# A change to a kernel

A Trainium2 kernel in raw Bass. Each change is traced through the code before it is run; then its result is given, and at the end why.

## The inputs

From the reference program:

~~~python
kernel_name = 'mk_decoder_preln_d1_seqx_r4_9b3c09'
~~~

The reference program's inputs, by name, type and shape:

~~~text
x: float32 [8, 512, 256]
ctx_768: float32 [8, 1601, 192]
mask_BxS2_bk0: bool [8, 1601]
L0_attn_Wq: float32 [256, 256]
L0_attn_bq: float32 [256]
L0_attn_Wk: float32 [256, 256]
L0_attn_bk: float32 [256]
L0_attn_Wv: float32 [256, 256]
L0_attn_bv: float32 [256]
L0_attn_Wm: float32 [256, 256]
L0_attn_bm: float32 [256]
L0_xattn_ln_x_g: float32 [192]
L0_xattn_ln_x_b: float32 [192]
L0_xattn_ln_l_g: float32 [256]
L0_xattn_ln_l_b: float32 [256]
L0_xattn_qn_g: float32 [64]
L0_xattn_kn_g: float32 [64]
L0_xattn_Wq: float32 [256, 256]
L0_xattn_Wkv: float32 [512, 192]
L0_xattn_Wlkv: float32 [512, 256]
L0_xattn_Wo: float32 [256, 256]
L0_xattn_bo: float32 [256]
L0_ffn_w_router: float32 [256, 8]
L0_ffn_w1: float32 [8, 256, 1024]
L0_ffn_b1: float32 [8, 1024]
L0_ffn_w2: float32 [8, 1024, 256]
L0_ffn_b2: float32 [8, 256]
~~~

## The kernel

This version passes the check below. Parts that the changes do not touch are left out, as marked.

~~~python
from contextlib import ExitStack
import concourse.bass as bass
from concourse import mybir
ALU = mybir.AluOpType
ACT = mybir.ActivationFunctionType
F32 = mybir.dt.float32
BF16 = mybir.dt.bfloat16
U32 = mybir.dt.uint32
U8 = mybir.dt.uint8
AX = mybir.AxisListType
ds = bass.ds
P = 128
B, S, D = 8, 512, 256
C = D // P
T = S // P
H, HS = 16, 16
SC, DC = 1601, 192
CT = -(-SC // P)
SCP = CT * P
KT = CT + T
XH, XD = 4, 64
E, HID, CAP = 8, 1024, 768
ST = CAP // P
# ... lines 24 to 26 left out
HEADROOM = 70.0
FAR = 1.0e6
Q_PARTS = [0, 0, 0, 1, 1, 2]
K_PARTS = [0, 1, 2, 0, 1, 0]
# ... lines 31 to 37 stand in the diff
NXU = XH * KT
NSU = H // 2 * 5
AHEAD = 3
HEAD_ROWS = 32
HEADS_UP = P // HEAD_ROWS
NG, NS = 2, 4
NPS, NPX = 10, 5
def steps(kind):
# ... lines 46 to 55 stand in the diff
        if u + AHEAD < NXU:
# ... lines 57 to 63 stand in the diff
        put(SCORES_AT + i * SCORES_PACE, "s_scores", i)
    for p in range(H // 2):
        put(SCORES_AT + (5 * p + 4) * SCORES_PACE + SUMS_LAG, "s_sums", p)
    for k in range(H // HEADS_UP):
        put(SCORES_AT + (10 * k + 9) * SCORES_PACE + SUMS_LAG + HEAD_LAG, "s_head", k)
    for h in range(XH):
# ... lines 70 to 83 stand in the diff
def placed(banks):
    after, total = {}, {}
    for kind in (FIRST, BOTH, LAST):
        n, after[kind] = 0, {}
        for step in steps(kind):
            n += banks.get(step[0], 0)
            after[kind][step] = n
        total[kind] = n
    return after, total
class Section:
    def __init__(self, kind, turn):
        self.kind, self.turn = kind, turn
        self.s = (turn, 1 if kind == BOTH else 0)
        self.x = (turn, 0)
        self.steps = steps(kind)
def sections(engine):
    yield Section(FIRST, 0)
    with engine.Fori(0, B - 1) as turn:
        yield Section(BOTH, turn)
# ... lines 103 to 106 left out
class Count:
    def __init__(self, sem, per, before=0):
        self.sem, self.per, self.before = sem, per, before
    def at(self, turn, k):
        return turn * self.per + (self.before + k)
    def of(self, element, k):
        turn, plus = element
        return turn * self.per + (self.before + plus * self.per + k)
class Tally:
    def __init__(self, sem, total):
        self.sem, self.total = sem, total
    def at(self, sec, k):
        if sec.kind == FIRST:
            return k
        return sec.turn * self.total[BOTH] + (self.total[FIRST] + k)
# ... lines 122 to 135 left out
def attention_and_routing(nc, a, kept, scratch):
    with ExitStack() as ctx:
        sb = lambda n, s, d=F32: ctx.enter_context(nc.sbuf_tensor(n, s, d))
        sem = lambda n: ctx.enter_context(nc.semaphore(n))
# ... lines 140 to 143 left out
        before = sb("before", [P, P])
        ones = sb("ones", [P, P])
        halves = sb("halves", [P, 2])
        minus_half = sb("minus_half", [P, KT * XH])
        eps = sb("eps", [P, T])
        rank = sb("rank", [P, T, E])
        w_self = {n: sb("w_" + n, [P, C, D]) for n in ("Wq", "Wk", "Wv", "Wm")}
        b_self = {n: sb("b_" + n, [P, C]) for n in ("bq", "bk")}
        spread = {n: sb("s_" + n, [P, D]) for n in ("bv", "bm", "bo")}
        xwqT = sb("xwqT", [P, C, D])
        xwoT = sb("xwoT", [P, C, D])
        xwlT = sb("xwlT", [P, C, 2 * D])
        xwcT = sb("xwcT", [P, C, 2 * D])
        router = sb("router", [P, C, E])
# ... lines 158 to 163 left out
        mask8 = sb("mask8", [B * CT, P], U8)
        maskf = sb("maskf", [B * CT, P])
        hide = sb("hide", [P, B * CT])
        ctx_bias = sb("ctx_bias", [P, B * CT])
        xs = sb("xs", [P, T, D])
        xx = sb("xx", [P, T, D])
        xn_s, xn_x = sb("xn_s", [P, T, D]), sb("xn_x", [P, T, D])
        xnT_s, xnT_x = sb("xnT_s", [P, C, S]), sb("xnT_x", [P, C, S])
        at_s, at_x = sb("at_s", [P, T, D]), sb("at_x", [P, T, D])
        stats = sb("stats", [P, CT, 6])
        tiles_of = {"s": T, "l": T, "c": CT, "r": T}
# ... lines 175 to 177 left out
        inv2 = sb("inv2", [P, T])
        stack = [sb("q_stack", [P, H, S], BF16), sb("k_stack", [P, H, S], BF16)]
        v_self = sb("v_self", [P, T, H, HEAD_ROWS])
# ... lines 181 to 189 stand in the diff
        key_bias = sb("key_bias", [P, KT])
        nmax_pad = sb("nmax", [P, P])
        nmax = nmax_pad[:, 0:H * T].rearrange("p (h t) -> p h t", h=H)
# ... lines 193 to 198 stand in the diff
        part_flat = pr_flat[:, 2 * C * S:].bitcast(BF16)
        part = [part_flat[:, i * 3 * C * S:(i + 1) * 3 * C * S].rearrange("p (j c s) -> p j c s", j=3, c=C)
                for i in range(2)]
# ... lines 202 to 204 left out
        qz = sb("qz", [P, XH, S])
        q_ss = sb("q_ss", [P, T * XH])
        q_inv = sb("q_inv", [P, T * XH])
        carry = sb("carry", [P, E])
        r = {n: sb("r_" + n, [P, T, E]) for n in ("lg", "ex", "pr", "eq", "oh0", "oh1", "m", "pos", "t")}
# ... lines 210 to 218 left out
        TOOK, n_products = placed(PRODUCTS)
        SCORED, n_scores = placed(SCORES)
        sems = {n: sem(n) for n in (
            "weights_loaded", "raw_loaded", "constants_made", "weight_turned", "weight_copied", "setup_step",
            "slots_cleared", "tables_made", "halves_made")}
        g_ready, g_taken = Tally(sem("product_ready"), n_products), Tally(sem("product_taken"), n_products)
        s_ready, s_done = Tally(sem("scores_ready"), n_scores), Tally(sem("exps_done"), n_scores)
        v_step = Tally(sem("vector_step"), {k: sum(DVE_STEPS[x] for x in st) for k, st in STAGES.items()})
        C_ = lambda n, per, before=0: Count(sem(n), per, before)
        x_in, c_in = C_("x_loaded", 16), C_("context_loaded", 32)
        normed = {n: C_(f"normed_{n}", 1) for n in tiles_of}
# ... lines 230 to 236 stand in the diff
        stored = C_("parts_stored", 6 * 16)
        stacked = C_("parts_stacked", 2 * NPART * 16)
        max_out, max_in = C_("maxima_stored", 16), C_("maxima_placed", 16)
        used = {"s": C_("self_probs_used", H // 2), "x": C_("cross_probs_used", NXU)}
        o_taken = {"s": C_("self_sums_taken", H // 4), "x": C_("cross_sums_taken", XH)}
        kb_ready = C_("key_bias_ready", 1)
        sq_ready = C_("key_squares_made", C)
        q_normed = C_("queries_normed", 1)
        x2_out = C_("residual_stored", 16, 1)
        ex_ready = C_("logit_exps_ready", 1)
        hot_ready = C_("choices_ready", 1)
        p_step = C_("pool_step", POOL_STEPS)
        slots_ready, scattered = C_("slots_ready", 2), C_("rows_scattered", 2 * T * 16)
        rows_free = C_("rows_free", 1, 1)
# ... lines 251 to 260 left out
        for i, n in enumerate(("g", "b")):
# ... lines 262 to 265 left out
        for i, n in enumerate(("qn_g", "kn_g")):
# ... lines 267 to 270 left out
        for b in range(B):
            m = a["mask_BxS2_bk0"][b, :]
            LOADS.append((mask8[b * CT:b * CT + full, :], m[0:full * P].rearrange("(t p) -> t p", p=P)))
            LOADS.append((mask8[b * CT + full:b * CT + full + 1, 0:left],
                          m[full * P:SC].rearrange("(a p) -> a p", a=1)))
        TURNED = [("Wq", 2, D, xwqT), ("Wo", 2, D, xwoT), ("Wlkv", 4, D, xwlT), ("Wkv", 4, DC, xwcT)]
        chunks = lambda w: [(k, min(P, w - k * P)) for k in range(-(-w // P))]
        @block.sync
        def _(sp):
            sp.wait_ge(sems["constants_made"], 4)
            for dst, src in LOADS:
                sp.dma_start(dst, src, allow_slow_non_contiguous=True).then_inc(sems["weights_loaded"], 16)
            for i, (n, t, w, _) in enumerate(TURNED):
                if i:
                    sp.wait_ge(sems["weight_turned"], C * i)
                sp.dma_start(raw[:, 0:t, 0:w], a["L0_xattn_" + n].rearrange("(t p) n -> p t n", p=P)
                             ).then_inc(sems["raw_loaded"], 16)
            for sec in sections(sp):
                for name, i in sec.steps:
                    if name == "load":
                        if sec.kind == BOTH:
                            sp.wait_ge(xx_made.sem, xx_made.of(sec.x, 1))
# ... lines 293 to 300 stand in the diff
                                     .rearrange("a p d -> (a p) d")).then_inc(c_in.sem, 16)
                    elif name == "s_parts" and i == 1:
                        for j in range(3):
                            for qk_ in range(2):
                                if j < 2:
                                    sp.wait_ge(rounded.sem, rounded.of(sec.s, 2 * j + qk_ + 1))
                                else:
                                    sp.wait_ge(rested.sem, rested.of(sec.s, 2 + qk_ + 1))
                                sp.dma_start(scratch["parts"][qk_, j, :, :].rearrange("(c p) s -> p c s", p=P),
                                             part[qk_][:, j, :, :]).then_inc(stored.sem, 16)
                        sp.wait_ge(stored.sem, stored.of(sec.s, 6 * 16))
                        for qk_, order in enumerate((Q_PARTS, K_PARTS)):
                            for j, p in enumerate(order):
                                sp.dma_start(stack[qk_][j * HS:(j + 1) * HS, :, :],
                                             scratch["parts"][qk_, p, :, :].rearrange("(h d) s -> d h s", d=HS)
                                             ).then_inc(stacked.sem, 16)
                    elif name == "s_maxT":
                        sp.wait_ge(g_taken.sem, g_taken.at(sec, TOOK[sec.kind][name, i]))
                        sp.dma_start(scratch["maxima"], nmaxT[:]).then_inc(max_out.sem, 16)
                        sp.wait_ge(max_out.sem, max_out.of(sec.s, 16))
                        sp.dma_start(stack[0][MAXROW:MAXROW + 1, :, :], scratch["maxima"]
                                     .rearrange("(a h t) p -> a h (t p)", a=1, h=H)).then_inc(max_in.sem, 16)
                    elif name == "r_stats":
                        sp.wait_ge(g_taken.sem, g_taken.at(sec, TOOK[sec.kind]["x_out", 0]))
                        sp.dma_start(scratch["resid"][rows(sec.x), :, :].rearrange("a (t p) d -> p (a t) d", p=P),
                                     xx[:]).then_inc(x2_out.sem, 16)
            sp.wait_ge(x2_out.sem, x2_out.at(B, 0))
        @block.gpsimd
        def _(pool):
            made = sems["constants_made"]
# ... lines 331 to 343 left out
            nc.gpsimd.memset(minus_half[:], -0.5).then_inc(made, 1)
# ... lines 345 to 351 left out
            for e in range(E):
                nc.gpsimd.memset(rank[:, :, e], float(E - e)).then_inc(made, 1)
            pool.wait_ge(made, 21 + E)
# ... lines 355 to 359 left out
            nc.gpsimd.memset(tick[:, 0:1], 0.0).then_inc(x2_out.sem, 1)
            for sec in sections(pool):
                n, ticks = [0], [1]
# ... lines 363 to 374 stand in the diff
                    for t in range(T):
                        add = nc.gpsimd.tensor_tensor(dst[:, t, :], src[:, t, :], spread[bias][:], ALU.add)
                    add.then_inc(done.sem, 1)
# ... lines 378 to 385 stand in the diff
                        step(nc.gpsimd.tensor_tensor(inv2[:], inv2[:], mv["l"][:, :, 1], ALU.mult))
# ... lines 387 to 394 stand in the diff
                        biased(xx, xs, "bo", xx_made)
                    elif name == "s_norm":
                        power("s")
                    elif name == "s_T":
                        pool.wait_ge(normed["s"].sem, normed["s"].of(sec.s, 1))
                        biased(xs, xs, "bm", xs_biased)
                    elif name == "l_qT":
# ... lines 402 to 410 stand in the diff
                        pool.wait_ge(slots_ready.sem, slots_ready.of(sec.x, 2))
                        held()
                        for t in range(T):
                            for k in range(2):
                                nc.gpsimd.indirect_dma_start(
                                    scratch["expert_in"], bass.IndirectOffsetOnAxis(slot[k][:, t:t + 1], 0),
                                    at_x[:, t, :], None, bounds_check=E * CAP - 1, oob_is_err=False
                                    ).then_inc(scattered.sem, 16)
                        pool.wait_ge(scattered.sem, scattered.of(sec.x, 2 * T * 16))
                        held()
                        nc.gpsimd.memset(tick[:, 0:1], 0.0).then_inc(rows_free.sem, 1)
# ... lines 422 to 429 stand in the diff
            for s in range(E * CAP // (P * T)):
                act.dma_start(scratch["expert_in"][s * P * T:(s + 1) * P * T, :]
                              .rearrange("(t p) d -> p t d", p=P), xn_x[:]).then_inc(sems["slots_cleared"], 16)
            for sec in sections(act):
                if sec.kind != FIRST:
                    act.wait_ge(g_taken.sem, g_taken.at(sec, 0))
                took = TOOK[sec.kind]
                for name, i in sec.steps:
                    k = SCORED[sec.kind][name, i]
                    if name == "s_q":
                        act.wait_ge(g_taken.sem, g_taken.at(sec, took[name, i]))
                        nc.scalar.activation(part[i][:, 0], qk[i], ACT.Copy).then_inc(rounded.sem, 1)
                    elif name == "s_rest":
                        act.wait_ge(rested.sem, rested.of(sec.s, i + 1))
                        nc.scalar.activation(part[i][:, 1], rest[i], ACT.Copy).then_inc(rounded.sem, 1)
                    elif name == "l_ss":
# ... lines 446 to 452 stand in the diff
                    elif name == "s_scores":
                        act.wait_ge(s_ready.sem, s_ready.at(sec, k))
                        if i >= NPS:
                            act.wait_ge(used["s"].sem, used["s"].of(sec.s, (i - NPS) // 5 + 1))
                        nc.scalar.activation(pr_s[:, i % NPS, :], SX(k - 1), ACT.Exp).then_inc(s_done.sem, 1)
                    elif name == "x_scores":
                        act.wait_ge(s_ready.sem, s_ready.at(sec, k))
# ... lines 460 to 466 stand in the diff
                        nc.scalar.activation(pr_x[:, i % NPX, :], SX(k - 1), ACT.Exp, bias=bias,
                                             scale=k_inv[:, j * XH + h:j * XH + h + 1]).then_inc(s_done.sem, 1)
                    elif name == "r_logits":
                        act.wait_ge(g_taken.sem, g_taken.at(sec, took[name, i]))
                        nc.scalar.activation(r["ex"][:], r["lg"][:], ACT.Exp).then_inc(ex_ready.sem, 1)
        @block.tensor
        def _(pe):
            mm, turn = nc.tensor.matmul, nc.tensor.transpose
            pe.wait_ge(sems["constants_made"], MADE)
            k = 0
            for i, (_, t, w, dst) in enumerate(TURNED):
                pe.wait_ge(sems["raw_loaded"], 16 * (i + 1))
                for ch, cw in chunks(w):
                    if k >= 4:
                        pe.wait_ge(sems["weight_copied"], k - 3)
                    for j in range(t):
                        last = turn(SX(k)[0:cw, j * P:(j + 1) * P], raw[:, j, ch * P:ch * P + cw], ident[:])
                    last.then_inc(sems["weight_turned"], 1)
                    k += 1
            pe.wait_ge(sems["setup_step"], 1)
            pe.wait_ge(sems["weight_copied"], k - 3)
            turn(SX(k)[:, 0:B * CT], maskf[:], ident[0:B * CT, 0:B * CT]).then_inc(sems["weight_turned"], 1)
            pe.wait_ge(sems["tables_made"], 1)
            pe.wait_ge(sems["weights_loaded"], 16 * len(LOADS))
            for sec in sections(pe):
                g, s = [0], [0]
                took = TOOK[sec.kind]
# ... lines 494 to 503 left out
                def whole(*step):
                    pe.wait_ge(g_taken.sem, g_taken.at(sec, took[step]))
                def turned(src, tiles, width=D):
                    for ch, cw in chunks(width):
                        for t0 in range(0, tiles, 4):
# ... lines 509 to 512 left out
                            last.then_inc(g_ready.sem, 1)
                def to_features(w, col, src, width, n, contract=D):
                    for t0 in range(0, n, 512):
# ... lines 516 to 520 left out
                        last.then_inc(g_ready.sem, 1)
                def to_tokens(w, col, src, tiles, contract=D):
                    for t0 in range(0, tiles, 2):
# ... lines 524 to 528 left out
                        last.then_inc(g_ready.sem, 1)
# ... lines 530 to 541 left out
                for name, i in sec.steps:
                    if name == "s_T":
                        pe.wait_ge(normed["s"].sem, normed["s"].of(sec.s, 1))
# ... lines 545 to 552 left out
                    elif name == "s_max":
# ... lines 554 to 565 left out
                        last.then_inc(g_ready.sem, 1)
                    elif name == "s_maxT":
                        whole("s_max", NSU - 1)
                        turn(bank()[:, 0:P], nmax_pad[:], ident[:]).then_inc(g_ready.sem, 1)
# ... lines 570 to 583 left out
                    elif name == "s_sums":
                        if i % 2 == 0 and i:
                            pe.wait_ge(o_taken["s"].sem, o_taken["s"].of(sec.s, i // 2))
                        if i == 0:
                            whole("s_v", 0)
                        pe.wait_ge(s_done.sem, s_done.at(sec, SCORED[sec.kind]["s_scores", 5 * i + 4]))
                        for hh in range(2):
# ... lines 591 to 593 left out
                            for k, (u, col) in enumerate(lies):
# ... lines 595 to 598 left out
                    elif name == "s_head":
# ... lines 600 to 603 left out
                        last.then_inc(g_ready.sem, 1)
                    elif name == "s_outT":
                        whole("s_head", H // HEADS_UP - 1)
                        turned(at_s, T)
                    elif name == "s_out":
                        whole("s_outT", 0)
                        to_tokens(w_self["Wm"], 0, xnT_s, T)
                    elif name == "l_T":
# ... lines 612 to 629 stand in the diff
                        to_tokens(xwcT, D, cT, CT)
                    elif name == "l_qT":
                        pe.wait_ge(q_normed.sem, q_normed.of(sec.x, 1))
                        turned(at_x, T)
                    elif name == "l_ss":
                        dst = bank()
                        pe.wait_ge(sq_ready.sem, sq_ready.of(sec.x, i + 1))
                        for j in range(KT):
                            last = mm(dst[:, 2 * j:2 * j + 2], xk2[:, j * P:(j + 1) * P], halves[:],
                                      start=True, stop=True)
                        last.then_inc(g_ready.sem, 1)
                    elif name == "x_scores":
                        h, j = divmod(i, KT)
                        dst = sbank()
                        if i == 0:
                            whole("l_qT", 0)
                        mm(dst, xk[:, h // 2, j * P:(j + 1) * P], qz[:, h, :], start=True, stop=True
                           ).then_inc(s_ready.sem, 1)
                    elif name == "x_sums":
                        h, j = divmod(i, KT)
                        if j == 0 and h:
                            pe.wait_ge(o_taken["x"].sem, o_taken["x"].of(sec.x, h))
                        pe.wait_ge(s_done.sem, s_done.at(sec, SCORED[sec.kind]["x_scores", i]))
                        mm(O["x"][0:XD + 1, :], xv[:, j, h, :], pr_x[:, i % NPX, :], start=j == 0, stop=j == KT - 1
                           ).then_inc(used["x"].sem, 1)
                    elif name == "x_head":
# ... lines 656 to 659 left out
                        last.then_inc(g_ready.sem, 1)
                    elif name == "x_T":
                        whole("x_head", XH - 1)
                        turned(at_x, T)
                    elif name == "x_out":
                        whole("x_T", 0)
                        to_tokens(xwoT, 0, xnT_x, T)
                    elif name == "r_T":
                        pe.wait_ge(normed["r"].sem, normed["r"].of(sec.x, 1))
                        turned(at_x, T)
                    elif name == "r_logits":
                        whole("r_T", 0)
                        dst = bank()
                        for t in range(T):
                            for ch in range(C):
                                last = mm(dst[:, t * E:(t + 1) * E], xnT_x[:, ch, t * P:(t + 1) * P],
                                          router[:, ch, :], start=ch == 0, stop=ch == C - 1)
                        last.then_inc(g_ready.sem, 1)
                    elif name == "r_places":
                        dst = bank()
                        pe.wait_ge(hot_ready.sem, hot_ready.of(sec.x, 1))
                        for t in range(T + 1):
                            for u in range(min(t + 1, T)):
                                last = mm(dst[:, t * E:(t + 1) * E], before[:] if u == t else ones[:],
                                          r["m"][:, u, :], start=u == 0, stop=u == min(t, T - 1))
                        last.then_inc(g_ready.sem, 1)
                    assert g[0] == took[name, i] and s[0] == SCORED[sec.kind][name, i], (name, i, g, s)
        @block.vector
        def _(dve):
            V = nc.vector
            made = sems["setup_step"]
            dve.wait_ge(sems["constants_made"], MADE)
            dve.wait_ge(sems["weights_loaded"], 16 * len(LOADS))
            V.tensor_copy(maskf[:], mask8[:]).then_inc(made, 1)
            for h in range(2):
                V.memset(halves[h * XD:(h + 1) * XD, h:h + 1], 1.0).then_inc(sems["halves_made"], 1)
# ... lines 696 to 705 left out
            for _, t, w, dst in TURNED:
                for ch, cw in chunks(w):
                    dve.wait_ge(sems["weight_turned"], k + 1)
                    V.tensor_copy(dst[0:cw, ch, 0:t * P], SX(k)[0:cw, 0:t * P]).then_inc(sems["weight_copied"], 1)
                    k += 1
            dve.wait_ge(sems["weight_turned"], k + 1)
            V.tensor_scalar(hide[:], SX(k)[:, 0:B * CT], -1.0, -NEG, ALU.add, ALU.mult).then_inc(made, 1)
            dve.wait_ge(made, 7)
            dve.wait_ge(sems["halves_made"], 2)
            V.tensor_scalar(ctx_bias[:], hide[:], shift[:, 0:1], None, ALU.add).then_inc(sems["tables_made"], 1)
            dve.wait_ge(sems["tables_made"], 1)
            for sec in sections(dve):
                g, n = [0], [0]
                def took():
                    g[0] += 1
                    dve.wait_ge(g_ready.sem, g_ready.at(sec, g[0]))
# ... lines 722 to 726 left out
                def variances(k, src, column):
# ... lines 728 to 730 left out
                    V.memset(vtick[:, column:column + 1], 0.0)
                    for t in range(tiles_of[k]):
                        last = V.bn_aggr(mv[k][:, t, :], stats[:, t, :])
# ... lines 734 to 740 stand in the diff
                    last.then_inc(normed[k].sem, 1)
                def copied(dst, tiles=T, width=D, gain=None):
                    for ch, cw in chunks(width):
                        for t0 in range(0, tiles, 4):
                            w = min(4, tiles - t0) * P
                            src, to = took()[0:cw, 0:w], dst[0:cw, ch, t0 * P:t0 * P + w]
# ... lines 747 to 752 left out
                def values(first, tiles):
                    for t0 in range(0, tiles, 2):
                        w = min(2, tiles - t0)
                        V.tensor_copy(xv[:, first + t0:first + t0 + w, :, 0:XD],
                                      took()[:, 0:w * D].rearrange("p (t h d) -> p t h d", t=w, h=XH)
# ... lines 758 to 764 left out
                def divided(stage, heads, width, dst):
                    sums = took().rearrange("p (t h d) -> p t h d", t=T, h=heads)
# ... lines 767 to 772 left out
                def add_residual(x):
                    for t0 in range(0, T, 2):
                        V.tensor_tensor(x[:, t0:t0 + 2, :], took().rearrange("p (t d) -> p t d", t=2),
# ... lines 776 to 779 left out
                for name, i in sec.steps:
# ... lines 781 to 791 left out
                    elif name == "s_rest":
                        dve.wait_ge(rounded.sem, rounded.of(sec.s, i + 1))
                        V.tensor_tensor(rest[i], qk[i], part[i][:, 0], ALU.subtract).then_inc(rested.sem, 1)
                    elif name == "s_parts":
                        dve.wait_ge(rounded.sem, rounded.of(sec.s, 2 + i + 1))
                        V.tensor_tensor(part[i][:, 2], rest[i], part[i][:, 1], ALU.subtract).then_inc(rested.sem, 1)
                    elif name == "s_v":
                        for t0 in range(0, T, 2):
                            src = took()
                            for t in range(t0, t0 + 2):
                                ins = V.tensor_tensor(
                                    v_self[:, t, :, 0:HS],
                                    src[:, (t - t0) * D:(t - t0 + 1) * D].rearrange("p (h d) -> p h d", h=H),
                                    spread["bv"][:].rearrange("p (h d) -> p h d", h=H), ALU.add)
                            ins.then_inc(g_taken.sem, 1)
                    elif name == "s_max":
                        pair_, u = divmod(i, 5)
                        src = took()
# ... lines 810 to 818 left out
                    elif name == "s_maxT":
                        V.tensor_copy(nmaxT[:], took()[0:H * T, 0:P]).then_inc(g_taken.sem, 1)
# ... lines 821 to 823 left out
                        divided("s", HEADS_UP, HS, at_s[:, :, i * HEADS_UP * HS:(i + 1) * HEADS_UP * HS])
                    elif name == "s_outT":
                        copied(xnT_s)
# ... lines 827 to 844 stand in the diff
                        for t0 in range(0, T, 2):
                            V.tensor_copy(at_x[:, t0:t0 + 2, :], took().rearrange("p (t d) -> p t d", t=2)
                                          ).then_inc(g_taken.sem, 1)
                        dve.wait_ge(g_taken.sem, g_taken.at(sec, g[0]))
                        step(V.tensor_tensor(xn_x[:], at_x[:], at_x[:], ALU.mult))
                        step(V.tensor_reduce(q_ss[:], xn_x[:].rearrange("p t (h d) -> p (t h) d", h=XH), AX.X,
# ... lines 851 to 853 left out
                    elif name == "l_k":
                        for oc in range(C):
                            V.tensor_copy(xk[:, oc, SCP:], took()).then_inc(g_taken.sem, 1)
                    elif name == "l_v":
                        values(CT, T)
                        dve.wait_ge(q_powered.sem, q_powered.of(sec.x, 1))
                        V.tensor_tensor(at_x[:].rearrange("p t (h d) -> p (t h) d", h=XH),
                                        at_x[:].rearrange("p t (h d) -> p (t h) d", h=XH),
                                        q_inv[:].unsqueeze(2).to_broadcast([P, T * XH, XD]), ALU.mult
                                        ).then_inc(q_normed.sem, 1)
                    elif name == "c_k":
                        for oc in range(C):
                            for t0 in range(0, SCP, 512):
                                w = min(512, SCP - t0)
                                V.tensor_copy(xk[:, oc, t0:t0 + w], took()[:, 0:w]).then_inc(g_taken.sem, 1)
                    elif name == "c_v":
                        values(0, CT)
                    elif name == "l_qT":
                        for ch in range(C):
                            src = took()
# ... lines 874 to 917 left out
                    elif name == "r_places":
# ... lines 919 to 921 left out
                        V.tensor_tensor(carry[:], src[:, T * E:(T + 1) * E], carry[:], ALU.add).then_inc(g_taken.sem, 1)
# ... lines 923 to 943 left out
def experts_and_combine(nc, a, kept, scratch, out):
    with ExitStack() as ctx:
        sb = lambda n, s, d=F32: ctx.enter_context(nc.sbuf_tensor(n, s, d))
        sem = lambda n: ctx.enter_context(nc.semaphore(n))
# ... lines 948 to 968 left out
        GX, GO, GA = 2 * C, ST // 2, HC * 2
        C_ = lambda n, per, before=0: Count(sem(n), per, before)
        loaded = [C_(f"weights_in_{i}", 4 * 16) for i in range(2)]
        g_ready, g_taken = C_("ffn_product_ready", 2 * (GX + GO)), C_("ffn_product_taken", 2 * (GX + GO), 1)
# ... lines 973 to 983 left out
        def _(sp):
            sp.dma_start(b1_rows[:], a["L0_ffn_b1"].rearrange("e (c p) -> (e c) p", p=P)).then_inc(b1_in, 16)
            with sp.Fori(0, E // 2) as i:
                for j in range(2):
                    e = 2 * i + j
                    sp.wait_ge(stored[j].sem, stored[j].at(i, 0))
# ... lines 990 to 998 left out
            with sp.Fori(0, B // 2) as i:
                for j in range(2):
                    sp.wait_ge(out_done[j].sem, out_done[j].at(i, 0))
# ... lines 1002 to 1004 left out
        def _(act):
            act.wait_ge(b1_turned, 1)
            nc.scalar.activation(b1T[:], A(0)[:, 0:E * HC], ACT.Copy).then_inc(b1_kept, 1)
# ... lines 1008 to 1023 left out
            for j in range(2):
                act.wait_ge(stored[j].sem, stored[j].at(E // 2, 0))
# ... lines 1026 to 1033 left out
        def _(pe):
            mm = nc.tensor.matmul
            pe.wait_ge(b1_in, 16)
            nc.tensor.transpose(A(0)[:, 0:E * HC], b1_rows[:], ident[0:E * HC, 0:E * HC]).then_inc(b1_turned, 1)
            pe.wait_ge(b1_kept, 1)
            with pe.Fori(0, E // 2) as i:
# ... lines 1040 to 1047 left out
                for j in range(2):
                    pe.wait_ge(loaded[j].sem, loaded[j].at(i, 4 * 16))
                    for ch in range(C):
                        for half in range(2):
# ... lines 1052 to 1055 left out
                            last.then_inc(g_ready.sem, 1)
# ... lines 1057 to 1065 left out
                    for t in range(ST):
# ... lines 1067 to 1073 left out
                        if t % 2:
                            last.then_inc(g_ready.sem, 1)
        @block.vector
        def _(dve):
            V = nc.vector
            with dve.Fori(0, E // 2) as i:
                g = [0]
                def took():
                    g[0] += 1
                    dve.wait_ge(g_ready.sem, g_ready.at(i, g[0]))
                    return G(g[0] - 1)
                for j in range(2):
# ... lines 1086 to 1091 left out
                    for t in range(0, ST, 2):
                        V.tensor_tensor(oe[j][:, t:t + 2, :], took().rearrange("p (t d) -> p t d", t=2),
                                        b2[j][:].unsqueeze(1).to_broadcast([P, 2, D]), ALU.add).then_inc(g_taken.sem, 1)
# ... lines 1095 to 1107 left out
        def _(pool):
            for i, x in enumerate((g_taken, h_done, *stored, added, *out_done)):
                nc.gpsimd.memset(tick[:, 2 + i:3 + i], 0.0).then_inc(x.sem, 1)
            for j in range(2):
                pool.wait_ge(stored[j].sem, stored[j].at(E // 2, 0))
            with pool.Fori(0, B // 2) as i:
                for j in range(2):
# ... lines 1115 to 1121 left out
                    for k in range(2):
                        for t in range(T):
                            nc.gpsimd.indirect_dma_start(
                                y[j][:, k, t, :], None, scratch["expert_out"],
                                bass.IndirectOffsetOnAxis(rows_at[j][:, k, t:t + 1], 0),
                                bounds_check=E * CAP - 1, oob_is_err=False).then_inc(gathered[j].sem, 16)
# ... lines 1128 to 1146 left out
~~~

## The check

Each version is built for the chip and then run in the instruction-level simulator with its race detector on. The run must end, and the outputs must be finite and agree with the reference within bounds. A version can fail by a data race, a semaphore race, a deadlock, NaN or inf, wrong values, a read of memory that it has not written, or a refusal by the build. The simulator fills memory that was never written with NaN and refuses most reads of bytes that still belong to an earlier tile.

## Change 1, to the kernel above

~~~diff
--- before.py
+++ after.py
@@ -31,7 +31,7 @@
 NPART = len(Q_PARTS)
 MAXROW = NPART * HS
 MADE = 35
-DVE_STEPS = {"s": 6, "x": 52}
+DVE_STEPS = {"s": 10, "x": 48}
 POOL_STEPS = 5
 FIRST, BOTH, LAST = "first", "both", "last"
 STAGES = {FIRST: "s", BOTH: "sx", LAST: "x"}
@@ -46,10 +46,9 @@
     plan = []
     def put(at_, name, i=0):
         plan.append((at_, name, i))
-    head_ = [("l_stats", 0), ("c_stats", 0), ("load", 0), ("l_norm", 0), ("l_T", 0), ("c_norm", 0), ("c_T", 0),
-             ("l_q", 0), ("s_stats", 0), ("s_norm", 0), ("l_k", 0), ("s_T", 0), ("s_q", 0), ("s_q", 1), ("l_v", 0),
-             ("s_rest", 0), ("s_rest", 1), ("c_k", 0), ("s_parts", 0), ("s_parts", 1), ("s_v", 0), ("l_qT", 0),
-             ("c_v", 0), ("l_ss", 0), ("s_max", 0), ("s_max", 1), ("s_max", 2), ("l_ss", 1)]
+    head_ = [("x_base", 0), ("load", 0), ("c_k", 0), ("l_T", 0), ("l_k", 0), ("s_stats", 0), ("l_q", 0), ("s_norm", 0),
+             ("l_ss", 0), ("s_T", 0), ("s_q", 0), ("s_q", 1), ("l_ss", 1), ("l_v", 0), ("s_rest", 0), ("s_rest", 1),
+             ("s_v", 0), ("s_parts", 0), ("s_parts", 1), ("l_qT", 0), ("c_v", 0)]
     for k, (name, i) in enumerate(head_):
         put(k - 100, name, i)
     for u in range(-AHEAD, NXU):
@@ -57,7 +56,9 @@
             put(u, "x_scores", u + AHEAD)
         if u >= 0:
             put(u + 0.1, "x_sums", u)
-    for i in range(3, NSU):
+    for k, name in enumerate(("sc_stats", "sc_norm", "sc_T")):
+        put(CONTEXT_AT + CONTEXT_PACE * k, name)
+    for i in range(NSU):
         put(MAX_AT + i * MAX_PACE, "s_max", i)
     put(MAX_AT + NSU * MAX_PACE, "s_maxT")
     for i in range(NSU):
@@ -70,14 +71,15 @@
         put((h + 1) * KT - 1 + HEAD_LAG, "x_head", h)
     for k, name in enumerate(("x_T", "x_out", "r_stats", "r_norm", "r_T", "r_logits", "r_best", "r_places")):
         put(NXU + 1 + TAIL_PACE * k, name)
-    put(200, "s_outT")
-    put(201, "s_out")
+    for k, name in enumerate(("s_outT", "s_out", "sl_stats", "sl_norm")):
+        put(200 + k, name)
     order = sorted(plan, key=lambda x: x[0])
     return [(name, i) for _, name, i in order if ("s" if name[0] == "s" or name == "load" else "x") in STAGES[kind]]
-MAX_AT, MAX_PACE = 0.5, 0.5
-SCORES_AT, SCORES_PACE, SUMS_LAG = 27.5, 1.25, 3.0
+CONTEXT_AT, CONTEXT_PACE = 1.2, 3.0
+MAX_AT, MAX_PACE = 6.5, 0.5
+SCORES_AT, SCORES_PACE, SUMS_LAG = 33.5, 1.2, 3.0
 HEAD_LAG, TAIL_PACE = 1.0, 1.5
-PRODUCTS = {"l_T": C, "c_T": C * -(-CT // 4), "l_q": T // 2, "l_k": C, "l_v": T // 2, "s_T": C, "s_q": C, "s_v": T // 2,
+PRODUCTS = {"l_T": C, "sc_T": C * -(-CT // 4), "l_q": T // 2, "l_k": C, "l_v": T // 2, "s_T": C, "s_q": C, "s_v": T // 2,
             "c_k": C * -(-SCP // 512), "l_qT": C, "c_v": -(-CT // 2), "l_ss": 1, "s_max": 1, "s_maxT": 1, "x_T": C, "s_head": 1, "x_head": 1,
             "x_out": T // 2, "r_T": C, "r_logits": 1, "r_places": 1, "s_outT": C, "s_out": T // 2}
 SCORES = {"x_scores": 1, "s_scores": 1}
@@ -181,9 +183,7 @@
         cb = sb("cb", [P, CT, D])
         cT = sb("cT", [P, C, SCP])
         xk = sb("xk", [P, C, KT * P])
-        cT_flat = cT[:].rearrange("p c s -> p (c s)")
-        raw = cT_flat[:, 0:4 * D].rearrange("p (t d) -> p t d", t=4)
-        xk2 = cT_flat[:, 0:KT * P]
+        raw = cT[:].rearrange("p c s -> p (c s)")[:, 0:4 * D].rearrange("p (t d) -> p t d", t=4)
         xv = sb("xv", [P, KT, XH, XD + 1])
         k_ss = sb("k_ss", [P, KT * XH])
         k_inv = sb("k_inv", [P, KT * XH])
@@ -193,6 +193,7 @@
         nmaxT = sb("nmaxT", [H * T, P], BF16)
         pr_s = sb("pr_s", [P, NPS, S])
         pr_x = sb("pr_x", [P, NPX, S])
+        xk2 = pr_x[:].rearrange("p n s -> p (n s)")[:, 0:KT * P]
         pr_flat = pr_s[:].rearrange("p n s -> p (n s)")
         pair = lambda x: x.rearrange("p (c s) -> p c s", c=C)
         qk = [pair(pr_flat[:, i * C * S:(i + 1) * C * S]) for i in range(2)]
@@ -230,7 +231,7 @@
         padded = {n: C_(f"variance_padded_{n}", 1) for n in tiles_of}
         powered = {n: C_(f"inverse_ready_{n}", 1) for n in tiles_of}
         q_padded, q_powered = C_("query_squares_ready", 1), C_("query_inverse_ready", 1)
-        k_powered = C_("key_inverse_ready", 1)
+        k_powered = C_("key_inverse_ready", C)
         xs_biased, xx_made = C_("self_bias_added", 1), C_("cross_bias_added", 1)
         rounded = C_("parts_rounded", 4)
         rested = C_("rests_made", 4)
@@ -293,8 +294,6 @@
                             sp.wait_ge(normed["l"].sem, normed["l"].of(sec.x, 1))
                         sp.dma_start(xs[:], a["x"][rows(sec.s), :, :].rearrange("a (t p) d -> p (a t) d", p=P)
                                      ).then_inc(x_in.sem, 16)
-                        if sec.kind == BOTH:
-                            sp.wait_ge(g_taken.sem, g_taken.at(sec, TOOK[BOTH]["c_T", 0]))
                         sp.dma_start(cb[:, 0:full, 0:DC], a["ctx_768"][rows(sec.s), 0:full * P, :]
                                      .rearrange("a (t p) d -> p (a t) d", p=P)).then_inc(c_in.sem, 16)
                         sp.dma_start(cb[0:left, full, 0:DC], a["ctx_768"][rows(sec.s), full * P:SC, :]
@@ -363,12 +362,12 @@
                 def step(ins):
                     n[0] += 1
                     ins.then_inc(p_step.sem, 1)
-                    pool.wait_ge(p_step.sem, p_step.of(sec.x, n[0]))
+                    pool.wait_ge(p_step.sem, p_step.of(sec.s, n[0]))
                 def held():
                     ticks[0] += 1
                     nc.gpsimd.tensor_tensor(tick[:, ticks[0]:ticks[0] + 1], ones[0:1, 0:1], ones[0:1, 0:1], ALU.add)
                 def power(k):
-                    pool.wait_ge(padded[k].sem, padded[k].of(sec.s if k == "s" else sec.x, 1))
+                    pool.wait_ge(padded[k].sem, padded[k].of(sec.x if k == "r" else sec.s, 1))
                     nc.gpsimd.tensor_tensor(inv[k][:], var[k][:], minus_half[:, 0:tiles_of[k]], ALU.pow
                                             ).then_inc(powered[k].sem, 1)
                 def biased(dst, src, bias, done):
@@ -378,8 +377,8 @@
                 if sec.kind != FIRST:
                     pool.wait_ge(g_taken.sem, g_taken.at(sec, 0))
                 for name, i in sec.steps:
-                    if name == "l_norm":
-                        pool.wait_ge(padded["l"].sem, padded["l"].of(sec.x, 1))
+                    if name == "sl_norm":
+                        pool.wait_ge(padded["l"].sem, padded["l"].of(sec.s, 1))
                         i1 = inv["l"][:]
                         step(nc.gpsimd.tensor_tensor(i1, var["l"][:], minus_half[:, 0:T], ALU.pow))
                         step(nc.gpsimd.tensor_tensor(inv2[:], i1, i1, ALU.mult))
@@ -387,8 +386,9 @@
                         step(nc.gpsimd.tensor_tensor(inv2[:], inv2[:], eps[:], ALU.add))
                         step(nc.gpsimd.tensor_tensor(inv2[:], inv2[:], minus_half[:, 0:T], ALU.pow))
                         nc.gpsimd.tensor_tensor(i1, i1, inv2[:], ALU.mult).then_inc(powered["l"].sem, 1)
-                    elif name == "c_norm":
+                    elif name == "sc_norm":
                         power("c")
+                    elif name == "x_base":
                         nc.gpsimd.tensor_copy(key_bias[:, 0:CT], ctx_bias[:, ds(sec.x[0] * CT, CT)]
                                               ).then_inc(kb_ready.sem, 1)
                         pool.wait_ge(x2_out.sem, x2_out.of(sec.x, 0))
@@ -402,9 +402,11 @@
                         pool.wait_ge(q_padded.sem, q_padded.of(sec.x, 1))
                         nc.gpsimd.tensor_tensor(q_inv[:], q_ss[:], minus_half[:, 0:T * XH], ALU.pow
                                                 ).then_inc(q_powered.sem, 1)
-                    elif name == "l_ss" and i == C - 1:
+                    elif name == "l_ss":
                         pool.wait_ge(g_taken.sem, g_taken.at(sec, TOOK[sec.kind][name, i]))
-                        nc.gpsimd.tensor_tensor(k_inv[:], k_ss[:], minus_half[:], ALU.pow).then_inc(k_powered.sem, 1)
+                        two = lambda x: x[:].rearrange("p (j h) -> p j h", h=XH)[:, :, 2 * i:2 * i + 2]
+                        nc.gpsimd.tensor_tensor(two(k_inv), two(k_ss), two(minus_half), ALU.pow
+                                                ).then_inc(k_powered.sem, 1)
                     elif name == "r_norm":
                         power("r")
                     elif name == "r_places":
@@ -422,8 +424,7 @@
                 if sec.kind == FIRST:
                     pool.wait_ge(sems["slots_cleared"], 16 * (E * CAP // (P * T)))
                     nc.gpsimd.memset(tick[:, 1:2], 0.0).then_inc(rows_free.sem, 1)
-                else:
-                    assert n[0] == p_step.per, n
+                assert n[0] == (p_step.per if "s" in STAGES[sec.kind] else 0), n
         @block.scalar
         def _(act):
             act.wait_ge(sems["constants_made"], 4)
@@ -446,7 +447,6 @@
                         if i == 0:
                             act.wait_ge(g_taken.sem, g_taken.at(sec, took["c_k", 0]))
                             act.wait_ge(g_taken.sem, g_taken.at(sec, took["l_k", 0]))
-                            act.wait_ge(g_ready.sem, g_ready.at(sec, took["c_v", 0]))
                         else:
                             act.wait_ge(g_ready.sem, g_ready.at(sec, took[name, i - 1]))
                         nc.scalar.activation(xk2, xk[:, i, :], ACT.Square).then_inc(sq_ready.sem, 1)
@@ -460,7 +460,9 @@
                         h, j = divmod(i, KT)
                         if i == 0:
                             act.wait_ge(kb_ready.sem, kb_ready.of(sec.x, 1))
-                            act.wait_ge(k_powered.sem, k_powered.of(sec.x, 1))
+                            act.wait_ge(g_ready.sem, g_ready.at(sec, took["l_ss", C - 1]))
+                        if i % (2 * KT) == 0:
+                            act.wait_ge(k_powered.sem, k_powered.of(sec.x, i // (2 * KT) + 1))
                         if i >= NPX:
                             act.wait_ge(used["x"].sem, used["x"].of(sec.x, i - NPX + 1))
                         bias = key_bias[:, j:j + 1] if j < CT else shift[:, 0:1]
@@ -612,18 +614,17 @@
                         pe.wait_ge(normed["l"].sem, normed["l"].of(sec.x, 1))
                         turned(xn_x, T)
                     elif name == "l_q":
-                        whole("l_T", 0)
                         to_tokens(xwqT, 0, xnT_x, T)
                     elif name == "l_k":
+                        whole("l_T", 0)
                         for oc in range(C):
                             to_features(xwlT, oc * P, xnT_x, P, S)
                     elif name == "l_v":
                         to_tokens(xwlT, D, xnT_x, T)
-                    elif name == "c_T":
-                        pe.wait_ge(normed["c"].sem, normed["c"].of(sec.x, 1))
+                    elif name == "sc_T":
+                        pe.wait_ge(normed["c"].sem, normed["c"].of(sec.s, 1))
                         turned(cb, CT)
                     elif name == "c_k":
-                        whole("c_T", 0)
                         for oc in range(C):
                             to_features(xwcT, oc * P, cT, P, SCP)
                     elif name == "c_v":
@@ -734,7 +735,7 @@
                     step(last)
                     V.tensor_scalar(var[k][:], mv[k][:, :, 1], EPS, None, ALU.add).then_inc(padded[k].sem, 1)
                 def normalise(k, dst, src):
-                    dve.wait_ge(powered[k].sem, powered[k].of(sec.s if k == "s" else sec.x, 1))
+                    dve.wait_ge(powered[k].sem, powered[k].of(sec.x if k == "r" else sec.s, 1))
                     for t in range(tiles_of[k]):
                         last = V.tensor_scalar(dst[:, t, :], src[:, t, :], mv[k][:, t, 0:1], inv[k][:, t:t + 1],
                                                ALU.subtract, ALU.mult)
@@ -827,18 +828,21 @@
                     elif name == "s_out":
                         dve.wait_ge(xs_biased.sem, xs_biased.of(sec.s, 1))
                         add_residual(xs)
-                    elif name == "l_stats":
+                    elif name == "sl_stats":
+                        dve.wait_ge(g_taken.sem, g_taken.at(sec, g[0]))
                         variances("l", xs, 1)
-                    elif name == "l_norm":
+                    elif name == "sl_norm":
+                        if sec.kind == FIRST:
+                            dve.wait_ge(sems["slots_cleared"], 16 * (E * CAP // (P * T)))
                         normalise("l", xn_x, xs)
-                    elif name == "c_stats":
-                        dve.wait_ge(c_in.sem, c_in.of(sec.x, 32))
+                    elif name == "sc_stats":
+                        dve.wait_ge(c_in.sem, c_in.of(sec.s, 32))
                         variances("c", cb[:, :, 0:DC], 2)
-                    elif name == "c_norm":
+                    elif name == "sc_norm":
                         normalise("c", cb[:, :, 0:DC], cb[:, :, 0:DC])
                     elif name == "l_T":
                         copied(xnT_x, gain=ln_l)
-                    elif name == "c_T":
+                    elif name == "sc_T":
                         copied(cT, CT, gain=ln_x)
                     elif name == "l_q":
                         dve.wait_ge(rows_free.sem, rows_free.of(sec.x, 0))
~~~

### Trace

1. The diff, in order.
 - `DVE_STEPS` goes from 6/52 to 10/48.
 - `head_` is reordered and adds `x_base`. The three `sc_*` steps go at 1.2, 4.2 and 7.2, all 40 `s_max` steps run from 6.5, and `sl_stats`, `sl_norm` go at 202 and 203.
 - `PRODUCTS` renames `c_T` to `sc_T`.
 - `xk2` moves from `cT` to `pr_x`.
 - `k_powered` has `per` = C.
 - SP loses its wait before the `cb` load.
 - Pool: `p_step` and `padded` follow `sec.s`, `x_base` is split off, `l_ss` runs per chunk, and the assertion changes.
 - ACT: the waits in `l_ss` and `x_scores` change.
 - PE: `whole("l_T")` moves to `l_k`, and `whole("c_T")` goes.
 - DVE: the variances and normalisations for "l" and "c" move to the s stage.

2. Stage filter. `name[0] == "s"` takes `sc_*` and `sl_*`; `x_base`, `c_k` and `c_v` stay x. FIRST therefore prepares context and xn_x of element 0, BOTH turn t prepares element t+1 and consumes t, and LAST only consumes. The FIRST products were s_T 2, s_q 4, s_v 2, s_max 40, s_maxT 1, s_head 4, s_outT 2, s_out 2 = 57. They become 57 + 2·4 = 65. Parity over `NG` = 2 is unchanged, and the BOTH total is unchanged. The score totals stay 40 and 108.

3. Step constants. Two calls of `variances` leave x and join s. The change of 4 fits two steps per call: 6+4 = 10, 52−4 = 48. The helper's first lines are left out, but both constants agree. On Pool the `sl_norm` chain has five `step` calls, so `n[0]` is 5 in FIRST and BOTH and 0 in LAST, as the assertion asks. `p_step.of(sec.s, n)` gives n in FIRST, 5+n in BOTH turn 0 and 35+n in turn 6.

4. Does the `cb` load overwrite a tile still being transposed? SP in BOTH first waits `xx_made.of(sec.x, 1)`. Pool makes that after `g_taken.at(sec, 0)`, which covers every product of the section before, `sc_T` included. The DVE reads of `cb` precede `normed["c"]`, which PE awaited. The removed wait is replaced by this chain. `c_in.of(sec.s, 32)` is 32 in FIRST and 64 in BOTH turn 0, the full count of both DMAs.

5. Does `load` damage `xs`? It also waits `normed["l"].of(sec.x, 1)`, which `sl_norm` in the section before now raises after reading xs. `biased(xx, xs, ...)` has finished by `xx_made`. `sl_stats` reads what `add_residual` wrote on the same engine. The Trainium skill's Vector page says that the drain does not make such a read safe; the new `dve.wait_ge(g_taken.sem, g_taken.at(sec, g[0]))` does.

6. `xn_x`. In FIRST twelve ACT DMAs read it; `sl_norm` waits `slots_cleared` at 192. In BOTH, PE reads it in `l_T`, DVE takes those products and then uses it as scratch in `l_q`, and `sl_norm` at 203 writes the next element. PE's next `l_T` waits `normed["l"].of(sec.x, 1)`: 1 in turn 0, 8 in LAST. The order holds.

7. `cT`. `c_k` is PE's first product of BOTH and has no `whole`. The write was `sc_T` of the section before; PE later passed `whole("s_outT", 0)` there, a higher taken count. Is it overwritten too soon? DVE copies `sc_T` at 7.2, after taking `c_k` and `c_v` (−80), so PE's reads are complete. In setup `raw` shares cT, but DVE has met the final `weight_turned` before sections start.

8. `xk2` in `pr_x`: 17·128 = 2176 floats fit in 5·512 = 2560, both F32. ACT's first Square comes after `g_taken.at(sec, 0)`, so the last `x_head`, behind all `x_sums`, was taken. The second Square waits for `l_ss` 0 ready. The first cross Exp waits `g_ready` of `l_ss` C−1, so PE has read xk2. The removed `c_v` wait guarded cT only.

9. Halved `k_inv`. Pool for i writes columns 4j+2i and 4j+2i+1 after `g_taken` of `l_ss` i. ACT reads column 4j+h and waits at i = 0 and i = 34 for `k_powered` 1 and 2: h 0,1 then h 2,3. Turn 3 gives 7 and 8. Can ACT read half 0 while Pool writes half 1? Whether or not it can, the bytes are disjoint, and so are those of `k_ss`. The DVE lines that write `k_ss` are left out; PE supplies two columns per j for chunk i. The three-dimensional SBUF operands suit GpSimd.

10. Can the new order deadlock? DVE `l_v` (13) waits for `q_powered`, which Pool makes at `l_qT` (19). Pool's entries before that are `x_base`, `s_norm`, `l_ss` 0, `s_T` and `l_ss` 1, and they need DVE entries up to 12 only, so it gets through. PE `l_ss` 1 needs ACT past `s_q` 0 and 1, whose products DVE takes at 10 and 11. PE `l_k` now precedes `l_q` and holds `whole("l_T", 0)`.

11. New pace. `s_sums` p falls at score index 5p+4+2.5 = 5p+6.5. Exp 5p+6 needs only sums p−1, so the ten slots suffice. `s_head` k is at 10k+12.33, after sums 2k+1 at 10k+11.5 and before sums 2k+2 at 10k+16.5, which needs the take of sums 2k+1. For x, Exp i waits on sum i−5, which lies at i−4.9 while the score lies at i−3. Neither closes a cycle.

12. Context order: DVE stats at 1.2, Pool power and DVE norm at 4.2, PE transpose at 7.2, all behind earlier head work. In FIRST the same steps run without x. `sl_norm` on Pool follows `r_places` in BOTH, whose inputs DVE makes earlier. `key_bias` and `xx` are rewritten after `g_taken.at(sec, 0)`, and `xx` also after `x2_out`.

13. Weighing: no fault is established. The riskiest new access is ACT's Square into `pr_x`. It is closed by `act.wait_ge(g_taken.sem, g_taken.at(sec, 0))` before it and the `g_ready` wait on `l_ss` C−1 after it. Left-out helpers, chiefly the `k_ss` writer and `bank()`, leave a small residue of doubt. The forecast is a pass.

Verdict before the run: it passes the check (chance of passing: 84 in 100).

### Result

The version failed with a data race.

~~~text
RaceCondition: Single-core race (core 0)
READ(xv) without proper synchronization with prior op WRITE(xv) which is DVE instruction #2196, but this READ is only synchronized with DVE instructions through #2195.
Prior Instruction I-5324 : DVE TensorCopy wait:S[product_ready]>=819 out=[dt.float32@xv_set+2600:[[4420, 128], [65, 8], [1, 64]]] in=[dt.float32@psum_set+512:[[4096, 128], [1, 512]]]  update:S[product_taken]++1
Current Instruction I-3767 :  PE Matmult wait:S[exps_done]>=807 out=[dt.float32@psum_set+1536:[[4096, 65], [1, 512]]] in=[dt.float32@pr_x_set:[[2560, 128], [1, 512]], dt.float32@xv_set+2600:[[4420, 128], [1, 65]]] start_tensor_calc=False stop_tensor_calc=False tile_size=(128, 128) tile_position=(0, 0)  update:S[cross_probs_used]++1
~~~

## Trying a fix

PE reads `xv` tile 10 (offset 2600 = 10·260) after `exps_done` 807, ordered only through DVE #2195. LAST starts at 65 + 7·104 = 793 products and 40 + 7·108 = 796 scores. So product 819 is the 26th, the sixth of seven in `c_v`, and score 807 is `x_scores` 10. Before the change, `l_ss` 1 followed `c_v` on DVE, so `k_powered` carried the copies to ACT and PE. The new `head_` line puts both `l_ss` steps before `c_v`. The bank waits likely trail by `NG` = 2 products, leaving the last two `c_v` copies, tiles 10 to 12, open; BOTH has `s_max` products before tile 10 is read, LAST has none before `x_head`. PE must await all of `c_v` before its first `x_sums`. Waiting at the reader keeps the new order and also covers `l_v`.

~~~diff
--- before.py
+++ after.py
@@ -651,4 +651,6 @@
                         if j == 0 and h:
                             pe.wait_ge(o_taken["x"].sem, o_taken["x"].of(sec.x, h))
+                        if i == 0:
+                            whole("c_v", 0)
                         pe.wait_ge(s_done.sem, s_done.at(sec, SCORED[sec.kind]["x_scores", i]))
                         mm(O["x"][0:XD + 1, :], xv[:, j, h, :], pr_x[:, i % NPX, :], start=j == 0, stop=j == KT - 1
~~~

The wait asks `product_taken` for 820 in LAST, so both open copies precede every `x_sums` read; tiles 13 to 16 were taken earlier. No deadlock follows: PE has issued all `c_v` products by then, and the DVE entries up to `c_v` need no cross sum. No count or space changes. The reported race lies in the final section, so little of the kernel can hide a second fault; left-out lines and the tail of LAST remain the risk. Chance of passing: 91 in 100.

The patched version passed the check.

The run confirms that waiting for all of `c_v` before the first `x_sums` ends the race and hides no second fault in the simulator; the patched version was not run on a chip. The patch cures the fault. It asks somewhat more than each read needs: the first sum reads tile 0 only, yet it now also waits for the copies of tiles 10 to 12. That the bank waits trail by two products stays a guess, since `bank()` is left out.

## Why change 1 failed

Engines are ordered only by semaphores, as the Trainium skill's overview states. In the passing kernel both `l_ss` steps followed `c_v`: Pool waited for `g_taken` through `l_ss` C−1, ACT for `k_powered`, and PE for `exps_done`. `whole("l_qT", 0)` stops before `c_v`. A chip may read the previous element's values if DVE lags.

The trace in hindsight. No step visited `xv`. Step 8 was right about the purpose of the removed ACT wait: while `xk2` lay in `cT`, that `g_ready` wait kept the Square behind PE's reads in `c_v`, and it did not wait for the last DVE copies. The step never asked what the old place of `l_ss`, after `c_v`, had ordered. Step 9 checked that the new `k_powered` waits cover `k_inv` and did not notice what else the old one carried. Step 10 tested the new order for deadlock only.

The printed code showed it: `head_` now ends with `("l_qT", 0), ("c_v", 0)`, and `x_sums` waits only for `o_taken` and `s_done`. Step 13's finding of no established fault, and its choice of `pr_x` as the riskiest access, were therefore wrong. Its residue of doubt pointed at the `k_ss` writer and `bank()`, not at `xv`. The product and score totals in step 2 and the lags in step 11 recount correctly.

To carry over. When a reordering moves a step that raised a semaphore ahead of another producer, recheck every reader that relied on that semaphore's chain for the other producer's writes. Do it separately for the last section, where interleaved steps that add waits are absent.
